# A change to a kernel

A Trainium2 kernel in raw Bass. Each change is traced through the code before it is run; then its result is given, and at the end why.

## The inputs

The reference program's inputs, by name, type and shape:

~~~text
L0_attn_hidden_states: float32 [8, 256, 128]
L0_attn_conv_w: float32 [128, 4]
L0_attn_Wq: float32 [128, 64]
L0_attn_Wk: float32 [128, 64]
L0_attn_Wv: float32 [128, 128]
L0_attn_Wb: float32 [128, 4]
L0_attn_Wg: float32 [128, 128]
L0_attn_norm_w: float32 [32]
L0_attn_Wo: float32 [128, 128]
L0_ffn_Wq: float32 [16, 64, 128]
L0_ffn_Wk: float32 [16, 64, 128]
L0_ffn_Wv: float32 [8, 64, 128]
L0_ffn_Ws: float32 [16, 8, 128]
L0_ffn_Wd: float32 [16, 8, 128]
L0_ffn_Wo: float32 [8, 128, 64]
~~~

## The kernel

This version passes the check below. Parts that the changes do not touch are left out, as marked.

~~~python
import concourse.bass as bass
from concourse import mybir
from contextlib import ExitStack
F32 = mybir.dt.float32
F32R = mybir.dt.float32r
ALU = mybir.AluOpType
ACT = mybir.ActivationFunctionType
X = mybir.AxisListType.X
B, L, C = 8, 256, 128
P = 128
NT = L // P
H, DH, E = 16, 64, 8
NQ, NL = 4, 32
DV1 = DH + 1
NPAIR = H * DH // P
HD, DK, DV, CH = 4, 16, 32, 64
DP = 32
LEVELS = 6
NEG_BIG = -3.0e38
CONSTS, MASKS = 17, 1
EPS = 1e-5
SETUP_JOBS = [("Wg", 1), ("Wv", 0), ("Wqk0", 4), ("Wqk1", 5), ("Wqk2", 4), ("Wqk3", 5), ("Wo", 4)]
NG, GH = 4, 4
BETWEEN = {0: ["v", "mT1", "blocks"], 1: ["xT", "aT"], 2: ["low", "gate", "pv0"], 3: [("qk", 0), "omix1"],
           4: [("qk", 2)], 5: [("shift", 1), ("qk", 4)], 6: [("shift", 3), ("qk", 6)], 7: [("shift", 5), ("qk", 7), "vmix0"], 8: [("shift", 7)]}
AFTER = {2: [("top", 0), "omix0", "pv1", ("top", 1)], 3: [("top", 2), ("qk", 1)],
         4: [("shift", 0), ("top", 3), "mix", "res", ("qk", 3)],
         5: [("shift", 2), "pvT", ("qk", 5)], 6: ["mT0", ("shift", 4)],
         7: [("shift", 6), "vmix1"], 8: ["vmix2", "vmix3", "stats", "denT", "weights", "normalize"]}
STAGE_OF = {"denT": "attend", "weights": "attend", "blocks": "output", "aT": "output", "res": "output", "mT1": "attend", "v": "attend", "stats": "norm", "normalize": "norm"}
STAGE_OF.update({f"omix{j}": "output" for j in range(2)})
FFN_ORDER = []
for k in range(9):
    if k < 8:
        FFN_ORDER.append(("attend", ("scores", k)))
    FFN_ORDER += [(STAGE_OF.get(what, "front"), what) for what in BETWEEN.get(k, ())]
    if k and k % 2 == 0:
        FFN_ORDER.append(("attend", ("values", k // 2 - 1)))
    FFN_ORDER += [(STAGE_OF.get(what, "front"), what) for what in AFTER.get(k, ())]
FFN_BANKS, side = {}, 0
for stage, what in FFN_ORDER:
    name, c = what if isinstance(what, tuple) else (what, None)
    if what in ("mT0", "mT1", "xT", "gate", "pv0", "pv1", "res", "denT") or name == "qk" or name[1:4] == "mix":
        FFN_BANKS[what] = [(f"qk{c}" if name == "qk" else what, side)]
        side = 1 - side
    elif name == "shift":
        FFN_BANKS[what] = [(f"S{h}", 2 + h % 2) for h in (2 * c, 2 * c + 1)]
    elif name == "scores":
        FFN_BANKS[what] = [(f"ST{c}{t}", 4 + t) for t in range(NT)]
    elif name == "values":
        FFN_BANKS[what] = [(f"at{c}", 6)] + ([("den", 7)] if c == 0 else [])
def ffn_jobs(stages):
    return [job for stage, what in FFN_ORDER if stage in stages for job in FFN_BANKS.get(what, ())]
INVERSE = [(w, k, t) for k in range(1, LEVELS)
           for w, t in ([("T", 0), ("T", 1), ("U", 0), ("V", 0), ("U", 1), ("V", 1)] if k < LEVELS - 1 else
                        [("T", 0), ("T", 1), ("V", 0), ("V", 1)])]
SCAN_AT = {1: ["S1"], 2: ["ws1"], 3: ["S2"], 4: ["ws2"], 6: ["S3"], 7: ["ws3"], 8: ["out"],
           9: ["square"], 13: ["gate"], 15: ["turn"], 17: ["residual"]}
FRONT_AT = {3: ["norms"], 5: ["beta"], 10: ["keys"], 12: ["gates"], 14: ["tq"], 16: ["gram00", "gram01"], 17: ["gram02", "gram03"],
            19: ["X0_0"], 20: ["gram10", "gram11"], 22: ["gram12", "gram13"], 24: ["X0_1"]}
PRE_AT = {8: ["stats"], 10: ["normalize"], 13: ["xT"], 15: ["conv3", "conv2"], 18: ["conv1", "conv0"], 20: ["silu"], 26: ["proj0"]}
DELTA_ORDER = [("scan", "start")]
for g, group in enumerate(INVERSE):
    DELTA_ORDER += [("inverse", group)] + [("scan", w) for w in SCAN_AT.get(g, ())] + [("front", w) for w in FRONT_AT.get(g, ())]
    DELTA_ORDER += [("pre", w) for w in PRE_AT.get(g, ())]
DELTA_ORDER += [("inverse", "WT"), ("pre", "proj1"), ("inverse", "Uv")]
DELTA_BANKS = {"S1": [("S1", 4)], "ws1": [("ws1", 5)], "S2": [("S2", 4)], "ws2": [("ws2", 5)], "S3": [("S3", 4)],
               "ws3": [("ws3", 5)], "out": [("o0", 5), ("o1", 4)], "turn": [("yT", 5)], "residual": [("fin", 4)],
               "WT": [("WT0", 5), ("WT1", 0)], "Uv": [("Uv", 4)], "xT": [("xT", 6)], "proj0": [("proj0", 7)], "proj1": [("proj1", 6)],
               "tq": [("tq0", 7), ("tq1", 6)]}
DELTA_BANKS.update({f"gram{t}{h}": [(f"gram{t}{h}", 7 - h % 2)] for t in range(NT) for h in range(HD)})
DELTA_BANKS.update({(w, k, t): [(f"{w}{k}{t}", {"T": t, "U": 2, "V": 3}[w])] for w, k, t in INVERSE})
DELTA_BANKS["V", LEVELS - 1, 1] = [(f"V{LEVELS - 1}1", 2)]
def delta_jobs(stages, tag):
    return [(name + tag, b) for stage, step in DELTA_ORDER if stage in stages for name, b in DELTA_BANKS.get(step, ())]
def parts(order, marks):
    steps, taken, out = [what for _, what in order], set(), []
    for mark, extra in marks:
        part = set(steps[:steps.index(mark) + 1]) - taken
        taken |= part
        out.append((part, list(extra)))
    return out + [(set(steps) - taken, [])]
FIRST_INPUTS = {"xT", "low", "gate", "pv0", "pv1", ("top", 0), ("top", 1)}
LAST_ATTENTION = parts(FFN_ORDER, [(("scores", 0), [("pre", "stats")]), (("scores", 1), [("pre", "normalize")]), (("values", 0), [("pre", "xT")]),
                                   (("scores", 3), [("pre", "conv3"), ("pre", "conv2")]), ("omix1", [("pre", "conv1"), ("pre", "conv0")]),
                                   (("scores", 4), [("pre", "silu")]), (("values", 1), [("pre", "proj0"), ("pre", "proj1"), ("front", "norms")]),
                                   (("scores", 5), [("front", "beta"), ("front", "keys"), ("front", "gates"), ("next", "stats")]),
                                   (("scores", 6), [("front", "tq"), ("next", "normalize")]), (("values", 2), [("front", "gram00"), ("front", "gram01"), ("next", "xT")]),
                                   (("scores", 7), [("front", "gram02"), ("front", "gram03"), ("front", "X0_0"), ("next", "conv3"), ("next", "conv2")]),
                                   (("shift", 7), [("front", "gram10"), ("front", "gram11"), ("next", "conv1"), ("next", "conv0")]),
                                   (("values", 3), [("front", "gram12"), ("front", "gram13"), ("next", "silu")]),
                                   ("weights", [("front", "X0_1"), ("next", "proj0"), ("next", "proj1")])])
FIRST_INVERSE = parts(DELTA_ORDER, [(INVERSE[1], ["blocks", "aT"]), (INVERSE[5], ["omix0"]), (INVERSE[8], ["omix1"]), (INVERSE[11], ["res"])])
LAST_INVERSE = parts(DELTA_ORDER, [(INVERSE[0], ["stats"]), (INVERSE[1], ["normalize"]), (INVERSE[3], ["xT"]), (INVERSE[4], ["low", "gate"]),
                                   (INVERSE[7], ["pv0"]), (INVERSE[8], [("top", 0)]),
                                   (INVERSE[10], ["pv1", "pvT", ("top", 1)]), (INVERSE[12], [("qk", 0)]), (INVERSE[14], [("top", 2)]),
                                   (INVERSE[16], [("qk", 1)]), (INVERSE[17], [("top", 3)]), (INVERSE[20], [("qk", 2)]), (INVERSE[24], [("qk", 3)])])
EARLY = set().union(*(extra for _, extra in LAST_INVERSE)) - {"stats", "normalize"}
EARLY_BANKS = [("xT", 6), ("gate", 7), ("pv0", 6), ("pv1", 7), ("qk0", 6), ("qk1", 7), ("qk2", 6), ("qk3", 7)]
LAST_SCAN = parts(DELTA_ORDER, [("S1", [("shift", 0)]), ("ws1", [("qk", 4)]), ("S2", [("shift", 1)]), ("ws2", [("qk", 5)]),
                               ("S3", [("shift", 2)]), ("ws3", [("qk", 6), ("shift", 3)]), ("out", ["mT0", ("shift", 4)]),
                               ("square", []), ("gate", [("shift", 5), ("qk", 7)]), ("turn", ["mix", ("shift", 6)])])
FRONT_REST = {what for _, what in FFN_ORDER} - EARLY - set().union(*(extra for _, extra in LAST_SCAN))
class Chain:
    def __init__(self, eng, sem):
        self.eng, self.sem, self.n = eng, sem, 0
    def link(self, ins):
        self.n += 1
        ins.then_inc(self.sem, 1)
        self.eng.wait_ge(self.sem, self.n)
class Jobs:
    def __init__(self, jobs, base, times):
        self.base, self.per, self.at = dict(base), {b: 0 for b in range(8)}, {}
        for name, bank in jobs:
            self.at[name] = (bank, self.per[bank])
            self.per[bank] += 1
        self.end = {b: base[b] + times * self.per[b] for b in range(8)}
    def bank(self, name):
        return self.at[name][0]
    def begin(self, b, i):
        return i * self.per[b] + self.base[b]
    def before(self, name, i):
        bank, k = self.at[name]
        return i * self.per[bank] + (self.base[bank] + k)
    def done(self, name, i):
        bank, k = self.at[name]
        return i * self.per[bank] + (self.base[bank] + k + 1)
def build(nc, hid, conv_w, dWq, dWk, dWv, dWb, dWg, norm_w, dWo, fWq, fWk, fWv, fWs, fWd, fWo, out):
    with ExitStack() as ctx:
        def sb(name, shape, dt=F32):
            return ctx.enter_context(nc.sbuf_tensor(name, shape, dt))
        def sem(name):
            return ctx.enter_context(nc.semaphore(name))
# ... lines 134 to 157 left out
        xT = sb("xT", [P, L])
        xTh = sb("xTh", [P, L], F32R)
        xTl = sb("xTl", [P, L], F32R)
        gate = sb("gate", [P, 64, E])
# ... lines 162 to 168 left out
        mix = sb("mix", [P, H, NT, E, 2])
        mixT = sb("mixT", [P, H, NL])
        pv = sb("pv", [P, NT, E, DH])
        pvT = sb("pvT", [P, NL, DH])
# ... lines 173 to 175 left out
        negm = sb("negm", [P, NT, P])
        nmT = sb("nmT", [P, 2, L], F32R)
        sel = sb("sel", [P, NPAIR, P], F32R)
        PT = sb("PT", [P, 8, NT, L])
# ... lines 180 to 187 left out
        aT = sb("aT", [P, NL, DH])
# ... lines 189 to 194 left out
        TT = sb("TT", [P, NT, HD, CH])
        with nc.sbuf_tensor("qkh", [P, NPAIR, 2, L], F32R) as qkh, nc.sbuf_tensor("qkl", [P, NPAIR, 2, L], F32R) as qkl:
# ... lines 197 to 199 left out
        def over(tensor, at, *shape):
            n = 1
            for m in shape:
                n *= m
            names = "abcd"[:len(shape)]
            return tensor[:, at:at + n].rearrange(f"p ({' '.join(names)}) -> p {' '.join(names)}", **dict(zip(names, shape)))
# ... lines 206 to 220 left out
        WT = over(f_bdo, 1024, L)
        WT_by_chunk = over(f_bdo, 1024, NT, 2, CH)
        Uv = over(f_bdo, 1280, NT, P)
        U = over(f_bdo, 1536, NT, P)
        St = over(f_PT, 1536, 4, P)
        NPR = 2 * HD * DK + 2 * HD * DV + HD
# ... lines 227 to 249 left out
        bank = [ctx.enter_context(nc.psum_tensor(f"bank{b}", [P, 512], F32)) for b in range(8)]
# ... lines 251 to 259 left out
        const_done = sem("const_done")
        W_hi = sem("W_hi")
        dve_step = sem("dve_step")
        pool_step = sem("pool_step")
        var_ready = sem("var_ready")
        rstd_ready = sem("rstd_ready")
        xn_ready = sem("xn_ready")
        xlo_ready = sem("xlo_ready")
        egate_ready = sem("egate_ready")
        mixT_ready = sem("mixT_ready")
        bdv_ready = sem("bdv_ready")
        pvT_in = sem("pvT_in")
        vmix_done = sem("vmix_done")
        qkhi_ready = sem("qkhi_ready")
        v_ready = sem("v_ready")
        maskT_ready = sem("maskT_ready")
        maskP_in = sem("maskP_in")
        den_ready = sem("den_ready")
        bdo_ready = sem("bdo_ready")
        aT_ready = sem("aT_ready")
        masks_done = sem("masks_done")
        dw_in = sem("dw_in")
        conv_ready = sem("conv_ready")
        hexp_ready = sem("hexp_ready")
        hT_ready = sem("hT_ready")
        ss_ready = sem("ss_ready")
        rn_ready = sem("rn_ready")
        gexp_ready = sem("gexp_ready")
        qkp_ready = sem("qkp_ready")
        X0_ready = sem("X0_ready")
        U_ready = sem("U_ready")
        tiles_begun = sem("tiles_begun")
        ms_ready = sem("ms_ready")
        rr_ready = sem("rr_ready")
        y_ready = sem("y_ready")
        stored = sem("stored")
        base = {b: 0 for b in range(8)}
        setup = Jobs(SETUP_JOBS, base, 1)
        def ffn_phase(base, early=()):
            phase = [Jobs([job for job in ffn_jobs(("front",)) if job[0] not in early], base, 1)]
            last = ((("output",), 1),) if early else ()
            for stages, times in ((("attend", "front"), 1), (("attend", "front", "output"), B - 2), (("attend", "output"), 1)) + last:
                phase.append(Jobs(ffn_jobs(stages), phase[-1].end, times))
            return phase
        ffn = [ffn_phase(setup.end)]
        side_jobs, side = [], 2
        for _, extras in LAST_ATTENTION:
            for stage, what in extras:
                for name, _ in DELTA_BANKS.get(what, ()):
                    side_jobs.append((name + ("n" if stage == "next" else ""), side))
                    side = 5 - side
        delta = [Jobs(side_jobs, ffn[0][-1].end, 1)]
        first_jobs = []
        for delta_part, ffn_part in FIRST_INVERSE:
            first_jobs += [job for stage, what in DELTA_ORDER if stage != "scan" and what in delta_part for job in DELTA_BANKS.get(what, ())]
            first_jobs += [job for what in ffn_part for job in FFN_BANKS.get(what, ())]
        delta.append(Jobs(first_jobs, delta[-1].end, 1))
        for k in range(1, B - 1):
            stages = ("inverse", "scan", "front", "pre") if k + 2 < B else ("inverse", "scan", "front")
            delta.append(Jobs(delta_jobs(stages, ""), delta[-1].end, 1))
        delta.append(Jobs(delta_jobs(("inverse", "scan"), "") + EARLY_BANKS, delta[-1].end, 1))
        delta.append(Jobs(delta_jobs(("scan",), ""), delta[-1].end, 1))
        ffn.append(ffn_phase(delta[-1].end, [name for name, _ in EARLY_BANKS]))
        def layer(eng, ffn_turns, delta_turn, chain=None, setup_first=None, setup_rest=None, before_delta=None, before_keys=None, before_inverse=None):
            def ffn_until_last(phase, turn):
                jobs = ffn[phase]
                turn(jobs[1], 0, 2, 1, 0, None)
                for i in range(B - 3):
                    turn(jobs[2], i, i + 3, i + 2, i + 1, i)
                turn(jobs[2], B - 3, None, B - 1, B - 2, B - 3)
            turn = ffn_turns[0]
            turn(ffn[0][0], 0, 0, None, None, None)
            if setup_first:
                setup_first()
            turn(ffn[0][0], 0, None, 0, None, None, FIRST_INPUTS)
            if setup_rest:
                setup_rest()
            turn(ffn[0][0], 0, 1, 0, None, None, {what for _, what in FFN_ORDER} - FIRST_INPUTS)
            ffn_until_last(0, turn)
            if before_delta:
                before_delta()
            for ffn_part, front_part in LAST_ATTENTION:
# ... lines 342 to 365 left out
        CREDIT = {b: 0 if b < 2 else 1 for b in range(8)}
        def turn(eng, jobs, name, i):
            b = jobs.bank(name)
            n = jobs.before(name, i) + CREDIT[b]
            if isinstance(n, int) and n == 0:
                return
            eng.wait_ge(free[b], n)
        def filled(eng, jobs, name, i):
            eng.wait_ge(full[jobs.bank(name)], jobs.done(name, i))
        def moved(eng, jobs, name, i):
            b = jobs.bank(name)
            eng.wait_ge(free[b], jobs.done(name, i) + CREDIT[b])
        def all_moved(eng, jobs, names, i, but=None):
            last = {}
            for name in sorted(names, key=lambda name: jobs.at[name][1]):
                last[jobs.bank(name)] = name
            for b, name in last.items():
                if b != but:
                    moved(eng, jobs, name, i)
        def group(j):
            return slice(8 * (j // 2) + j % 2, 8 * (j // 2) + 8, 2)
        def chunk(c):
            return slice(CH * c, CH * c + CH)
        def heads(h):
            return slice(DH * (h % 2), DH * (h % 2) + DH)
        block = ctx.enter_context(nc.Block())
        @block.sync
        def _(sp):
# ... lines 394 to 404 left out
            sp.dma_start(dWo_sb[:, :], dWo).then_inc(dw_in, 16)
            def ffn_turn(phase):
                def turn_of(jobs, i, norm, front, attend, output, part=None):
                    for stage, what in FFN_ORDER:
                        if part is not None and what not in part:
# ... lines 410 to 417 left out
                        elif front is not None and what == "pvT":
# ... lines 419 to 422 left out
                            for n_e in range(NT * E):
                                sp.dma_start(pvT[2 * n_e::32, :, :], pv[:, n_e // E, n_e % E, :]).then_inc(pvT_in, 16)
                return turn_of
            layer(sp, (ffn_turn(0), ffn_turn(1)), lambda *turn, **more: None)
# ... lines 427 to 433 left out
        def _(pool):
# ... lines 435 to 437 left out
            pool.affine_select(out=ident[:, :], in_=ident[:, :], compare_op=ALU.not_equal, fill=1.0,
                               base=0, pattern=[[-1, P]], channel_multiplier=1).then_inc(ident_ready, 1)
            def constants():
                for e in range(E):
                    pool.memset(tie[:, e:e + 1], float(E - e)).then_inc(const_done, 1)
                pool.memset(pvT[:, :, :], 0.0).then_inc(const_done, 1)
                pool.memset(mix[:, :, :, :, :], 0.0).then_inc(const_done, 1)
                step.link(pool.memset(ones[:, :, :], 0.0))
                for g in range(NG):
# ... lines 447 to 468 left out
            def masks():
                pool.wait_ge(ident_ready, 1)
                def keep(ap, base, pattern, channel):
                    step.link(pool.affine_select(out=ap, in_=ap, compare_op=ALU.is_ge, fill=0.0, base=base, pattern=pattern,
                                                 channel_multiplier=channel))
# ... lines 474 to 499 left out
            def delta_turn(jobs, i, tag, inverse, scan, front, s, part=None, pre=None):
                AA, XX = AA_of[1 - s], XX_of[1 - s]
                for stage, what in DELTA_ORDER:
                    if part is not None and what not in part:
                        continue
                    if stage == "pre" and pre is not None and what == "stats":
                        pool.wait_ge(var_ready, pre + (B + 1))
                        pool.tensor_tensor(rstd[:, :], vare[:, :], neg_half16[:, 0:NT], ALU.pow).then_inc(rstd_ready, 1)
                    if stage == "front" and front is not None:
# ... lines 509 to 512 left out
                    if stage == "scan" and scan is not None and what == "square":
                        pool.wait_ge(ms_ready, scan + 1)
                        pool.tensor_tensor(rr[:, :, :], ms[:, :, :], neg_half16[:, 0:NT * HD].rearrange("p (n g) -> p n g", n=NT),
                                           ALU.pow).then_inc(rr_ready, 1)
            def ffn_turn(phase):
                def turn_of(jobs, i, norm, front, attend, output, part=None):
                    for stage, what in FFN_ORDER:
                        if part is not None and what not in part:
                            continue
                        if norm is not None and what == "stats":
                            pool.wait_ge(var_ready, norm + (2 * phase * B + 1))
                            pool.tensor_tensor(rstd[:, :], vare[:, :], neg_half16[:, 0:NT], ALU.pow).then_inc(rstd_ready, 1)
                        elif stage == "front" and front is not None:
                            if what == "mix":
                                pool.wait_ge(mixT_ready, front + (phase * B + 1))
                                for j in range(0, NL, 8):
                                    pool.tensor_tensor(mix_rows[:, j:j + 8, :, :],
# ... lines 530 to 532 left out
                        elif output is not None and what == "blocks":
                            pool.wait_ge(maskP_in, 16 * GH * (output + (phase * B + 1)))
                            for j in range(0, NL, 8):
                                pool.tensor_tensor(bdo[:, j:j + 8, :, :],
# ... lines 537 to 542 left out
        def _(dve):
# ... lines 544 to 546 left out
            def setup_first():
                dve.wait_ge(const_done, CONSTS)
                dve.wait_ge(ident_ready, 1)
            def setup_rest():
                for j in range(4):
                    b = setup.bank(f"Wqk{j}")
                    dve.wait_ge(W_hi, j + 1)
                    dve.tensor_tensor(Wl[:, group(j), :], bank[b][:, :].rearrange("p (n c) -> p n c", c=P),
                                      Wh[:, group(j), :].bitcast(F32), ALU.subtract).then_inc(free[b], 1)
                dve.wait_ge(hid_in, 16)
            def layer_stats(i):
                for t in range(NT):
                    last = dve.bn_stats(stat[:, t, :], x[:, bass.ds(i * NT + t, 1), :].rearrange("p a c -> p (a c)"))
                step.link(last)
                dve.tensor_tensor(mv[:, :, 0], stat[:, :, 1], stat[:, :, 4], ALU.add)
                dve.tensor_tensor(mv[:, :, 1], stat[:, :, 1], stat[:, :, 4], ALU.subtract)
                step.link(dve.tensor_tensor(mv[:, :, 2], stat[:, :, 2], stat[:, :, 5], ALU.add))
                dve.tensor_scalar(mean[:, :], mv[:, :, 0], 0.5, None, ALU.mult)
                dve.scalar_tensor_tensor(mv[:, :, 3], mv[:, :, 1], 0.25, mv[:, :, 1], ALU.mult, ALU.mult)
                step.link(dve.tensor_scalar(mv[:, :, 2], mv[:, :, 2], 1.0 / C, EPS, ALU.mult, ALU.add))
                dve.tensor_tensor(vare[:, :], mv[:, :, 2], mv[:, :, 3], ALU.add).then_inc(var_ready, 1)
            def normalize(i, ln, to):
                dve.wait_ge(rstd_ready, ln + 1)
                for t in range(NT):
                    dve.tensor_scalar(to[:, t, :], x[:, bass.ds(i * NT + t, 1), :].rearrange("p a c -> p (a c)"),
                                      mean[:, t:t + 1], rstd[:, t:t + 1], ALU.subtract, ALU.mult).then_inc(xn_ready, 1)
            def delta_turn(jobs, i, tag, inverse, scan, front, s, part=None, pre=None):
                qk_w, v_w = 2 * HD * DK, HD * DV
                def heads_over(ap, width):
                    return ap.unsqueeze(3).to_broadcast([P, NT, HD, width])
                def by_head(ap, width):
                    return ap.rearrange("p n (h d) -> p n h d", d=width)
                def pre_step(what):
# ... lines 580 to 594 left out
                    elif what == "silu":
                        dve.wait_ge(hexp_ready, pre + 1)
                        dve.scalar_tensor_tensor(hT[:, :], hexp[:, :], 1.0, hacc[:, :], ALU.add, ALU.mult).then_inc(hT_ready, 1)
                def front_step(what):
# ... lines 599 to 613 left out
                    elif what == "keys":
                        dve.wait_ge(rn_ready, front + 1)
                        for w, at, g in ((2, 0, 0), (0, HD * DK, HD)):
                            step.link(dve.tensor_tensor(qkp[:, :, w, :, 0:DK], by_head(pr[:, :, at:at + HD * DK], DK),
                                                        heads_over(rn[:, :, g:g + HD], DK), ALU.mult))
                        dve.tensor_tensor(qkp[:, :, 1, :, 0:DK], qkp[:, :, 0, :, 0:DK], heads_over(beta, DK), ALU.mult).then_inc(qkp_ready, 1)
                    elif what == "gates":
                        dve.tensor_tensor(by_head(vb[:, :, :], DV), by_head(pr[:, :, qk_w:qk_w + v_w], DV), heads_over(beta, DV), ALU.mult)
# ... lines 622 to 669 left out
                for stage, what in DELTA_ORDER:
                    if part is not None and what not in part:
                        continue
                    if stage == "inverse" and inverse is not None and what[0] == "T":
# ... lines 674 to 676 left out
                        dve.tensor_tensor(TT[:, t, :, :], bank[jobs.bank(job)][:, 0:HD * CH].rearrange("p (h t) -> p h t", h=HD),
                                          own_mlev[:, k - 1, :].unsqueeze(1).to_broadcast([P, HD, CH]),
                                          ALU.mult).then_inc(free[jobs.bank(job)], 1)
                    elif stage == "scan" and scan is not None:
                        scan_step(what)
# ... lines 682 to 685 left out
                if inverse is not None and (part is None or "Uv" in part):
                    moved(dve, jobs, f"Uv{tag}", i)
            def ffn_turn(phase):
                def turn_of(jobs, i, norm, front, attend, output, part=None):
                    n = None if front is None else front + phase * B
                    def groups(ap):
                        return ap.unsqueeze(2).to_broadcast([P, 64, E])
# ... lines 693 to 712 left out
                    def value_mix():
                        dve.wait_ge(egate_ready, n + 1)
                        for t in range(NT):
                            last = dve.scalar_tensor_tensor(mix[:, :, t, :, 0], egate[:, t, :, :], 1.0, mask_of[n % 2][:, t, 0, :, :], ALU.add, ALU.mult)
                        step.link(last)
                        dve.transpose(mixT[:, :, :], mix[:, :, :, :, :].rearrange("p h n e x -> p h (n e x)")).then_inc(mixT_ready, 1)
                    def low_part(c):
                        b = jobs.bank(f"qk{c}")
                        dve.wait_ge(qkhi_ready, NPAIR * n + (c + 1))
                        dve.tensor_tensor(qkl[:, c, :, :], bank[b][:, :].rearrange("p (a t) -> p a t", a=2),
                                          qkh[:, c, :, :].bitcast(F32), ALU.subtract).then_inc(free[b], 1)
                    def head_max(h):
                        b = jobs.bank(f"S{h}")
                        filled(dve, jobs, f"S{h}", i)
                        dve.tensor_reduce(negm[:, :, DH * (h % 2) + h // 2], bank[b][:, :].rearrange("p (n j) -> p n j", n=NT),
                                          X, ALU.max, negate=True).then_inc(free[b], 1)
                    def front_step(what):
                        name, c = what if isinstance(what, tuple) else (what, None)
                        if what == "low":
                            moved(dve, jobs, "xT", i)
                            dve.tensor_tensor(xTl[:, :], xT[:, :], xTh[:, :].bitcast(F32), ALU.subtract).then_inc(xlo_ready, 1)
                        elif name == "top":
                            top_two(c)
# ... lines 736 to 742 left out
                    def output_weights():
                        b = jobs.bank("denT")
                        filled(dve, jobs, "denT", i)
                        step.link(dve.reciprocal(rden[:, :].rearrange("p (n g j) -> p n g j", n=NT, g=NG),
                                                 bank[b][:, 0:L].rearrange("p (n j c) -> p n c j", n=NT, j=GH)[:, :, 0:NG, :]))
                        dve.sem_inc(free[b], 1)
                        step.link(dve.tensor_tensor(maskw[:, :, :].rearrange("p e (n h) -> p n h e", n=NT), mask_of[attend % 2][:, :, 1, :, :],
                                                    rden[:, :].rearrange("p (n h) -> p n h", n=NT).unsqueeze(3).to_broadcast([P, NT, H, E]),
                                                    ALU.mult))
                        dve.transpose(maskT[:, :, :], maskw[:, :, :]).then_inc(maskT_ready, 1)
                    def output_step(what):
                        if what == "aT":
                            for half in range(2):
                                last = dve.transpose(aT[:, :, 32 * half:32 * half + 32], attnT[:, half, :, :])
                            last.then_inc(aT_ready, 1)
                        elif what == "res":
                            xi = x[:, bass.ds(output * NT, NT), :]
                            filled(dve, jobs, "res", i)
                            dve.scalar_tensor_tensor(xi, bank[jobs.bank("res")][:, 0:NT * C].rearrange("p (n c) -> p n c", c=C),
                                                     0.5, xi, ALU.mult, ALU.add).then_inc(free[jobs.bank("res")], 1)
                    for stage, what in FFN_ORDER:
                        if part is not None and what not in part:
# ... lines 765 to 782 left out
            def past_zeros():
                dve.wait_ge(masks_done, MASKS)
                dve.wait_ge(dw_in, 8 * 16)
                step.link(dve.tensor_scalar(normw[:, :], normw[:, :], 0.5, None, ALU.mult))
            def odd_zeros():
                step.link(dve.memset(qkp_of[1][:, :, :, :, DK:DP], 0.0))
            def even_zeros():
                step.link(dve.memset(qkp_of[0][:, :, :, :, DK:DP], 0.0))
                step.link(dve.memset(St[:, 0, :], 0.0))
# ... lines 792 to 794 left out
        def _(act):
# ... lines 796 to 798 left out
            def setup_first():
                filled(act, setup, "Wg", 0)
                act.activation(WgT[:, :], bank[1][:, 0:2 * P], ACT.Copy).then_inc(free[1], 1)
                filled(act, setup, "Wv", 0)
                act.activation(WvT[:, :], bank[0][:, :], ACT.Copy).then_inc(free[0], 1)
            def setup_rest():
                for j in range(4):
                    filled(act, setup, f"Wqk{j}", 0)
                    act.activation(Wh[:, group(j), :], bank[setup.bank(f"Wqk{j}")][:, :].rearrange("p (n c) -> p n c", c=P),
                                   ACT.Copy).then_inc(W_hi, 1)
                filled(act, setup, "Wo", 0)
                act.activation(WoT[:, :, :], bank[setup.bank("Wo")][:, :].rearrange("p (n c) -> p n c", c=P),
                               ACT.Copy).then_inc(free[setup.bank("Wo")], 1)
            def ffn_turn(phase):
                def turn_of(jobs, i, norm, front, attend, output, part=None):
                    def read(name):
                        filled(act, jobs, name, i)
                        return bank[jobs.bank(name)]
                    def freeing(name):
                        return free[jobs.bank(name)]
                    def probabilities(c):
                        if c >= 4:
                            filled(act, jobs, f"at{c // 2 - 2}", i)
                        slot = 2 * c % 8
                        for a in range(2):
                            act.activation(PT[:, slot + a, :, :], read(f"ST{c}{a}")[:, :].rearrange("p (t i) -> p t i", t=NT),
                                           ACT.Exp, scale=DH ** -0.5).then_inc(freeing(f"ST{c}{a}"), 1)
                    def attn_out(g):
                        o = read(f"at{g}")
                        for half in range(2):
                            last = act.activation(attnT[:, half, :, :].rearrange("p l (q n g) -> p n q l g", q=NQ, n=NT)[:, :, :, :, g],
                                                  o[:, L * half:L * half + L].rearrange("p (n q l) -> p n q l", n=NT, q=NQ), ACT.Copy)
                        last.then_inc(freeing(f"at{g}"), 1)
                        if g == NG - 1:
                            act.activation(den[:, :], read("den")[:, 0:L], ACT.Copy).then_inc(den_ready, 1)
                    def high_part(c):
                        act.activation(qkh[:, c, :, :], read(f"qk{c}")[:, :].rearrange("p (a t) -> p a t", a=2),
                                       ACT.Copy).then_inc(qkhi_ready, 1)
                    def expert_values(t):
                        act.activation(pv[:, t, :, :], read(f"pv{t}")[:, :].rearrange("p (e d) -> p e d", d=DH),
                                       ACT.Copy).then_inc(freeing(f"pv{t}"), 1)
                    def front_step(what):
                        name, c = what if isinstance(what, tuple) else (what, None)
                        if what == "xT":
                            act.activation(xT[:, :], read("xT")[:, 0:L], ACT.Copy)
                            act.activation(xTh[:, :], read("xT")[:, 0:L], ACT.Copy).then_inc(freeing("xT"), 1)
                        elif what == "gate":
                            act.activation(gate[:, :, :], read("gate")[:, :].rearrange("p (g e) -> p g e", e=E),
                                           ACT.Copy).then_inc(freeing("gate"), 1)
                            moved(act, jobs, "gate", i)
                            act.activation(egate[:, :, :, :], gate[:, :, :].rearrange("p (n s h) e -> p n s (h e)", n=NT, s=2)[:, :, 0, :],
# ... lines 850 to 860 left out
                    def maxima(half):
                        act.activation(nmT[:, half, :], read(f"mT{half}")[:, 0:L], ACT.Copy).then_inc(freeing(f"mT{half}"), 1)
                    for stage, what in FFN_ORDER:
# ... lines 864 to 868 left out
                        elif stage == "attend" and attend is not None:
# ... lines 870 to 873 left out
                            elif name == "values":
                                if c == 0 and output is not None:
                                    act.wait_ge(aT_ready, output + (phase * B + 1))
                                attn_out(c)
                        elif output is not None and name[0:4] == "omix":
# ... lines 879 to 886 left out
                return turn_of
            def delta_turn(jobs, i, tag, inverse, scan, front, s, part=None, pre=None):
                XX, qkT = XX_of[s], qkT_of[1 - s]
                def out_of(job):
                    filled(act, jobs, job + tag, i)
                    return bank[jobs.bank(job + tag)]
                def freeing(job):
                    return free[jobs.bank(job + tag)]
                for stage, what in DELTA_ORDER:
                    if part is not None and what not in part:
                        continue
                    if stage == "inverse" and inverse is not None:
                        if what[0] in ("U", "V") and what != "Uv":
                            (w, k, t), job = what, f"{what[0]}{what[1]}{what[2]}"
                            act.activation(XX[:, HD * t:HD * t + HD, 0 if w == "U" else 1, :],
                                           out_of(job)[:, 0:HD * CH].rearrange("p (h t) -> p h t", h=HD), ACT.Copy).then_inc(freeing(job), 1)
                        elif what == "WT":
                            for c in range(2):
# ... lines 905 to 914 left out
                    elif stage == "pre" and pre is not None:
                        if what == "xT":
                            act.activation(xpad[:, 3:3 + L], out_of("xT")[:, 0:L], ACT.Copy).then_inc(freeing("xT"), 1)
                        elif what == "conv0":
                            act.wait_ge(conv_ready, pre + 1)
                            act.activation(hexp[:, :], hacc[:, :], ACT.Tanh, scale=0.5).then_inc(hexp_ready, 1)
                        elif what in ("proj0", "proj1"):
                            act.activation(pr[:, int(what[4]), :], out_of(what)[:, 0:NPR], ACT.Copy, scale=0.5).then_inc(freeing(what), 1)
                    elif stage == "front" and front is not None:
# ... lines 924 to 931 left out
                        elif what == "tq":
                            for t in range(NT):
                                act.activation(qkT[:, t, :, :].rearrange("p w t -> p (w t)"), out_of(f"tq{t}")[:, 0:3 * P],
                                               ACT.Copy).then_inc(freeing(f"tq{t}"), 1)
            layer(act, (ffn_turn(0), ffn_turn(1)), delta_turn, None, setup_first, setup_rest)
        @block.tensor
        def _(pe):
            pe.wait_ge(ident_ready, 1)
            def weights_turned(job, source, at, n):
                turn(pe, setup, job, 0)
                b = setup.bank(job)
                for k in range(n):
                    last = pe.transpose(bank[b][:, P * k:P * k + P], source[:, at + k, :], ident[:, :])
                last.then_inc(full[b], 1)
            def setup_first():
                pe.wait_ge(Wg_in, 2 * 16)
                weights_turned("Wg", wst, 20, 2)
                pe.wait_ge(Wv_in, 16)
                weights_turned("Wv", wst, 16, 4)
                pe.wait_ge(const_done, CONSTS)
            def setup_rest():
                pe.wait_ge(Wqk_in, 2 * 16)
                for j in range(4):
                    weights_turned(f"Wqk{j}", wst, NPAIR * (j % 2) + 4 * (j // 2), 4)
                pe.wait_ge(Wo_in, 16)
                weights_turned("Wo", wo_pairs, 0, 4)
                moved(pe, setup, "Wqk2", 0)
                moved(pe, setup, "Wqk3", 0)
            def ffn_turn(phase):
                def turn_of(jobs, i, norm, front, attend, output, part=None):
                    def out_of(name):
                        turn(pe, jobs, name, i)
                        return bank[jobs.bank(name)]
                    def done(last, name):
                        last.then_inc(full[jobs.bank(name)], 1)
                    def inputs_turned():
                        o = out_of("xT")
                        pe.wait_ge(xn_ready, 2 * front + (4 * phase * B + 2))
                        for t in range(NT):
                            last = pe.transpose(o[:, P * t:P * t + P], xf[:, t, :], ident[:, :])
                        done(last, "xT")
                    def gates():
                        moved(pe, jobs, "xT", i)
                        o = out_of("gate")
                        for t in range(NT):
                            last = pe.matmul(o[:, 2 * P * t:2 * P * t + 2 * P], xT[:, P * t:P * t + P], WgT[:, :], start=True, stop=True)
                        done(last, "gate")
                    def expert_values(t):
                        o = out_of(f"pv{t}")
                        done(pe.matmul(o[:, :], xT[:, P * t:P * t + P], WvT[:, :], start=True, stop=True), f"pv{t}")
                    def project(c):
                        o = out_of(f"qk{c}")
                        for a in range(2):
                            h, oa = 2 * c + a, o[:, L * a:L * a + L]
                            pe.matmul(oa, Wh[:, h, :], xTh[:, :], start=True, stop=False)
                            pe.matmul(oa, Wh[:, h, :], xTl[:, :], start=False, stop=False)
                            last = pe.matmul(oa, Wl[:, h, :], xTh[:, :], start=False, stop=True)
                        done(last, f"qk{c}")
                    def shift_scores(c):
                        o = [out_of(f"S{2 * c + a}") for a in range(2)]
                        for t in range(NT):
                            last = [pe.matmul(o[a][:, L * t:L * t + L], qkh[heads(a), c, 0, P * t:P * t + P], qkh[heads(a), c, 1, :],
                                              start=True, stop=True) for a in range(2)]
                        for a in range(2):
                            done(last[a], f"S{2 * c + a}")
                    def scores(c):
                        o = [out_of(f"ST{c}{a}") for a in range(2)]
                        for keys, queries in ((qkh, qkh), (qkh, qkl), (qkl, qkh)):
                            for t in range(NT):
                                for a in range(2):
                                    pe.matmul(o[a][:, L * t:L * t + L], keys[heads(a), c, 1, P * t:P * t + P], queries[heads(a), c, 0, :],
                                              start=keys is qkh and queries is qkh and t == 0, stop=False, skip_group_check=True)
                        last = [pe.matmul(o[a][:, :].rearrange("p (t i) -> p t i", t=NT), sel[heads(a), c, :],
                                          nmT[heads(a), c // 4, :].unsqueeze(1).to_broadcast([DH, NT, L]),
                                          start=False, stop=True, skip_group_check=True) for a in range(2)]
                        for a in range(2):
                            done(last[a], f"ST{c}{a}")
# ... lines 1009 to 1026 left out
                    def maxima_turned(half):
                        o = out_of(f"mT{half}")
                        for t in range(NT):
                            last = pe.transpose(o[:, P * t:P * t + P], negm[:, t, :], ident[:, :])
                        done(last, f"mT{half}")
# ... lines 1032 to 1117 left out
                def out_of(job):
                    turn(pe, jobs, job + tag, i)
                    return bank[jobs.bank(job + tag)]
                def done(last, job):
                    last.then_inc(full[jobs.bank(job + tag)], 1)
                def wait_moved(job):
                    moved(pe, jobs, job + tag, i)
# ... lines 1125 to 1202 left out
                def pre_step(what):
                    if what == "xT":
                        pe.wait_ge(xn_ready, 2 * pre + (2 * B + 2))
                        o = out_of("xT")
                        for t in range(NT):
                            last = pe.transpose(o[:, P * t:P * t + P], xn[:, t, :], ident[:, :])
                        done(last, "xT")
                    elif what in ("proj0", "proj1"):
                        pe.wait_ge(hT_ready, pre + 1)
                        t = int(what[4])
                        done(pe.matmul(out_of(what)[:, 0:NPR], hT[:, P * t:P * t + P], dW[:, :], start=True, stop=True), what)
# ... lines 1214 to 1246 left out
_INS = ["L0_attn_hidden_states", "L0_attn_conv_w", "L0_attn_Wq", "L0_attn_Wk", "L0_attn_Wv", "L0_attn_Wb", "L0_attn_Wg",
        "L0_attn_norm_w", "L0_attn_Wo", "L0_ffn_Wq", "L0_ffn_Wk", "L0_ffn_Wv", "L0_ffn_Ws", "L0_ffn_Wd", "L0_ffn_Wo"]
def kernel(**inputs):
# ... lines 1250 to 1254 left out
    for name in _INS:
        a = np.ascontiguousarray(inputs[name])
        arrays[name] = a
        args.append(nc.dram_tensor(name, a.shape, mybir.dt.from_np(a.dtype), kind="ExternalInput").ap())
    args.append(nc.dram_tensor("out", (B, L, C), F32, kind="ExternalOutput").ap())
# ... lines 1260 to 1263 left out
~~~

## The check

Each version is built for the chip and then run in the instruction-level simulator with its race detector on. The run must end, and the outputs must be finite and agree with the reference within bounds. A version can fail by a data race, a semaphore race, a deadlock, NaN or inf, wrong values, a read of memory that it has not written, or a refusal by the build. The simulator fills memory that was never written with NaN and refuses most reads of bytes that still belong to an earlier tile. The race detector takes semaphore waits and drains, with what follows from them, as order. Queue order serves between TensorE's matmuls and transposes, except in the row-tile case below; on another engine it does not order a compute instruction's write after an earlier compute instruction's read, whatever the distance. It also counts as data races, when nothing orders them, two engines on one PSUM bank and 32-partition quadrant, reads included; two matmuls from different row tiles of one tiling mode into one bank and quadrant; and two Pool instructions in which different Q7 cores both read or both write the same 16 partitions, the cores being counted from each operand's start partition. A wait on an engine's compute instruction covers its earlier compute instructions. Most reads of SBUF or PSUM bytes last written under another tensor's name are refused, padding included.

## Change 1, to the kernel above

~~~diff
--- before.py
+++ after.py
@@ -21,22 +21,15 @@
 EPS = 1e-5
 SETUP_JOBS = [("Wg", 1), ("Wv", 0), ("Wqk0", 4), ("Wqk1", 5), ("Wqk2", 4), ("Wqk3", 5), ("Wo", 4)]
 NG, GH = 4, 4
-BETWEEN = {0: ["v", "mT1", "blocks"], 1: ["xT", "aT"], 2: ["low", "gate", "pv0"], 3: [("qk", 0), "omix1"],
-           4: [("qk", 2)], 5: [("shift", 1), ("qk", 4)], 6: [("shift", 3), ("qk", 6)], 7: [("shift", 5), ("qk", 7), "vmix0"], 8: [("shift", 7)]}
-AFTER = {2: [("top", 0), "omix0", "pv1", ("top", 1)], 3: [("top", 2), ("qk", 1)],
-         4: [("shift", 0), ("top", 3), "mix", "res", ("qk", 3)],
-         5: [("shift", 2), "pvT", ("qk", 5)], 6: ["mT0", ("shift", 4)],
-         7: [("shift", 6), "vmix1"], 8: ["vmix2", "vmix3", "stats", "denT", "weights", "normalize"]}
 STAGE_OF = {"denT": "attend", "weights": "attend", "blocks": "output", "aT": "output", "res": "output", "mT1": "attend", "v": "attend", "stats": "norm", "normalize": "norm"}
 STAGE_OF.update({f"omix{j}": "output" for j in range(2)})
-FFN_ORDER = []
-for k in range(9):
-    if k < 8:
-        FFN_ORDER.append(("attend", ("scores", k)))
-    FFN_ORDER += [(STAGE_OF.get(what, "front"), what) for what in BETWEEN.get(k, ())]
-    if k and k % 2 == 0:
-        FFN_ORDER.append(("attend", ("values", k // 2 - 1)))
-    FFN_ORDER += [(STAGE_OF.get(what, "front"), what) for what in AFTER.get(k, ())]
+ATTEND_STEPS = [("scores", 0), "v", "mT1", "blocks", ("scores", 1), "xT", ("scores", 2), "low", "aT", "gate", "pv0", ("scores", 3),
+                ("values", 0), ("top", 0), "pv1", "pvT", ("top", 1), "omix0", ("top", 2), ("qk", 0), ("qk", 1), ("values", 1),
+                ("top", 3), "mix", ("scores", 4), ("shift", 0), "omix1", ("scores", 5), ("shift", 1), ("qk", 2), ("qk", 3), "res",
+                ("values", 2), "stats", "normalize", ("scores", 6), ("shift", 2), ("qk", 4), ("scores", 7), ("shift", 3), ("qk", 5),
+                ("shift", 4), "vmix0", ("qk", 6), "mT0", ("shift", 5), ("qk", 7), ("values", 3), ("shift", 6), "vmix1", ("shift", 7),
+                "vmix2", "denT", "weights", "vmix3"]
+FFN_ORDER = [(STAGE_OF.get(what, "attend" if what[0] in ("scores", "values") else "front"), what) for what in ATTEND_STEPS]
 FFN_BANKS, side = {}, 0
 for stage, what in FFN_ORDER:
     name, c = what if isinstance(what, tuple) else (what, None)
@@ -46,11 +39,13 @@
     elif name == "shift":
         FFN_BANKS[what] = [(f"S{h}", 2 + h % 2) for h in (2 * c, 2 * c + 1)]
     elif name == "scores":
-        FFN_BANKS[what] = [(f"ST{c}{t}", 4 + t) for t in range(NT)]
+        FFN_BANKS[what] = [(f"ST{c}{a}", (2 if c in (1, 3) else 4) + a) for a in range(2)]
     elif name == "values":
         FFN_BANKS[what] = [(f"at{c}", 6)] + ([("den", 7)] if c == 0 else [])
 def ffn_jobs(stages):
     return [job for stage, what in FFN_ORDER if stage in stages for job in FFN_BANKS.get(what, ())]
+def without_side_banks(jobs):
+    return [(name, 4 + b % 2 if name[0:2] == "ST" else b) for name, b in jobs]
 INVERSE = [(w, k, t) for k in range(1, LEVELS)
            for w, t in ([("T", 0), ("T", 1), ("U", 0), ("V", 0), ("U", 1), ("V", 1)] if k < LEVELS - 1 else
                         [("T", 0), ("T", 1), ("V", 0), ("V", 1)])]
@@ -81,14 +76,14 @@
         out.append((part, list(extra)))
     return out + [(set(steps) - taken, [])]
 FIRST_INPUTS = {"xT", "low", "gate", "pv0", "pv1", ("top", 0), ("top", 1)}
-LAST_ATTENTION = parts(FFN_ORDER, [(("scores", 0), [("pre", "stats")]), (("scores", 1), [("pre", "normalize")]), (("values", 0), [("pre", "xT")]),
-                                   (("scores", 3), [("pre", "conv3"), ("pre", "conv2")]), ("omix1", [("pre", "conv1"), ("pre", "conv0")]),
-                                   (("scores", 4), [("pre", "silu")]), (("values", 1), [("pre", "proj0"), ("pre", "proj1"), ("front", "norms")]),
-                                   (("scores", 5), [("front", "beta"), ("front", "keys"), ("front", "gates"), ("next", "stats")]),
-                                   (("scores", 6), [("front", "tq"), ("next", "normalize")]), (("values", 2), [("front", "gram00"), ("front", "gram01"), ("next", "xT")]),
-                                   (("scores", 7), [("front", "gram02"), ("front", "gram03"), ("front", "X0_0"), ("next", "conv3"), ("next", "conv2")]),
-                                   (("shift", 7), [("front", "gram10"), ("front", "gram11"), ("next", "conv1"), ("next", "conv0")]),
-                                   (("values", 3), [("front", "gram12"), ("front", "gram13"), ("next", "silu")]),
+LAST_ATTENTION = parts(FFN_ORDER, [(("scores", 0), [("pre", "stats")]), (("scores", 1), [("pre", "normalize")]), (("scores", 2), [("pre", "xT")]),
+                                   (("scores", 3), [("pre", "conv3"), ("pre", "conv2")]), (("values", 0), [("pre", "conv1"), ("pre", "conv0")]),
+                                   ("omix0", [("pre", "silu")]), (("values", 1), [("pre", "proj0"), ("pre", "proj1"), ("front", "norms")]),
+                                   (("scores", 4), [("front", "beta"), ("front", "keys"), ("front", "gates"), ("next", "stats")]),
+                                   (("scores", 5), [("front", "tq"), ("next", "normalize")]), ("res", [("front", "gram00"), ("front", "gram01"), ("next", "xT")]),
+                                   (("values", 2), [("front", "gram02"), ("front", "gram03"), ("front", "X0_0"), ("next", "conv3"), ("next", "conv2")]),
+                                   (("scores", 6), [("front", "gram10"), ("front", "gram11"), ("next", "conv1"), ("next", "conv0")]),
+                                   (("scores", 7), [("front", "gram12"), ("front", "gram13"), ("next", "silu")]),
                                    ("weights", [("front", "X0_1"), ("next", "proj0"), ("next", "proj1")])])
 FIRST_INVERSE = parts(DELTA_ORDER, [(INVERSE[1], ["blocks", "aT"]), (INVERSE[5], ["omix0"]), (INVERSE[8], ["omix1"]), (INVERSE[11], ["res"])])
 LAST_INVERSE = parts(DELTA_ORDER, [(INVERSE[0], ["stats"]), (INVERSE[1], ["normalize"]), (INVERSE[3], ["xT"]), (INVERSE[4], ["low", "gate"]),
@@ -299,7 +294,8 @@
             phase = [Jobs([job for job in ffn_jobs(("front",)) if job[0] not in early], base, 1)]
             last = ((("output",), 1),) if early else ()
             for stages, times in ((("attend", "front"), 1), (("attend", "front", "output"), B - 2), (("attend", "output"), 1)) + last:
-                phase.append(Jobs(ffn_jobs(stages), phase[-1].end, times))
+                jobs = ffn_jobs(stages)
+                phase.append(Jobs(jobs if early or "front" in stages else without_side_banks(jobs), phase[-1].end, times))
             return phase
         ffn = [ffn_phase(setup.end)]
         side_jobs, side = [], 2
~~~

### Trace

1. The hunks, in the diff's order.
 - `BETWEEN`, `AFTER` and the loop are replaced by the literal `ATTEND_STEPS`.
 - `scores` jobs move: c = 1 and c = 3 now use banks 2 and 3, the others stay on 4 and 5.
 - `without_side_banks` maps ST jobs back to banks 4/5.
 - The marks of `LAST_ATTENTION` are rewritten, with the same extras in the same order.
 - `ffn_phase` applies `without_side_banks` to the stage set without "front" when `early` is empty.
 - `FIRST_INVERSE`, `LAST_INVERSE`, `EARLY_BANKS`, `LAST_SCAN` and the formula of `FRONT_REST` stay as they were.

2. Are all the steps still there? The new list has scores 0–7, values 0–3, top 0–3, qk 0–7, shift 0–7, omix0/1, vmix0–3, v, mT0, mT1, blocks, xT, low, aT, gate, pv0, pv1, pvT, mix, res, stats, normalize, denT and weights. None is dropped. The stage test `what[0] in ("scores", "values")` on a string looks at one letter, so "v" and "vmix0" do not match by accident. "v" is "attend" through `STAGE_OF`. This closes.

3. Banks dealt by `side`, by hand: mT1 0, xT 1, gate 0, pv0 1, pv1 0, omix0 1, qk0 0, qk1 1, omix1 0, qk2 1, qk3 0, res 1, qk4 0, qk5 1, vmix0 0, qk6 1, mT0 0, qk7 1, vmix1 0, vmix2 1, denT 0, vmix3 1. "mix" does not match `name[1:4] == "mix"`, since its slice is "ix". The old order had mT0 (`AFTER[6]`) before vmix0 (`BETWEEN[7]`). The new order has vmix0 before mT0, both on bank 0.

4. Do ST1 and ST3 collide with the S jobs on banks 2/3? In a turn with attend and front, bank 2 holds ST10, ST30, S0, S2, ..., S14. `Jobs` takes that order from `FFN_ORDER`, the order in which PE issues. `turn` waits on `free[2]`, incremented by ACT after each Exp and by DVE after each `head_max`. Every bank use starts after the previous evacuation, across engines too. The counts agree.

5. Do the side jobs of `delta[0]`, on banks 2 and 3, still start at the right count in the last attention of layer 0? `ffn[0][-1]` has stages ("attend", "output"); S jobs are front jobs, and `without_side_banks` sends ST11 to 4 + 3 % 2 = 5 and ST10 to 4. Banks 2 and 3 therefore have no job in that phase, and `delta[0]` starts at its end. In the second layer `early` is set and no side jobs share those banks. This is consistent.

6. The `LAST_ATTENTION` marks, in position order, are scores 0, 1, 2, 3, values 0, omix0, values 1, scores 4, 5, res, values 2, scores 6, 7, weights. Positions increase, so no part is empty. The extras keep their sequence, so the side banks alternate as before.

7. PT slots: `probabilities(c)` for c >= 4 waits for `at{c // 2 - 2}`. Scores 4 needs at0, and scores 6 and 7 need at1. Values 0 and values 1 both precede scores 4 on PE, so those waits can be met.

8. qkh reuse: qk c of the next batch must come after scores c of this batch. qk0 and qk1 follow scores 3; qk2 and qk3 follow scores 5; qk4 follows scores 6; qk5, qk6 and qk7 follow scores 7. ACT waits for `full` of the qk job, a PE instruction behind those scores matmuls, and a wait on an engine's compute instruction covers its earlier compute instructions.

9. negm: `maxima_turned` transposes all of `negm[:, t, :]`. Shift 4 now precedes mT0, so DVE's `head_max` of S8 and S9 may write columns 4 and 68 while PE reads. The printed function waits only through `turn` on bank 0. The call site is left out and may wait for more, and who evacuates vmix0 is left out too. A race here is possible but not shown.

10. Parts that split a Jobs order: is the issue order per bank still the Jobs order wherever a front is issued in pieces? The first front of layer 0 issues `FIRST_INPUTS`, then the rest. On bank 0 that is gate, pv0's neighbour pv1, then qk0 and on; on bank 1 xT, pv0, then qk1. These precede the rest in `FFN_ORDER`, so that split is in order.

11. The second layer's first front is split three ways. `EARLY` jobs have their own list, `EARLY_BANKS`. The remaining front jobs are `Jobs([job for job in ffn_jobs(("front",)) if job[0] not in early], base, 1)`, in `FFN_ORDER`. On bank 0 they are qk4 (k = 0), vmix0 (k = 1), mT0 (k = 2), vmix1 (k = 3). On bank 1 they are qk5, qk6, qk7, vmix2, vmix3.

12. Now the issue order. `LAST_SCAN` is unchanged: `("ws1", [("qk", 4)])`, `("ws2", [("qk", 5)])`, `("ws3", [("qk", 6), ("shift", 3)])`, `("out", ["mT0", ("shift", 4)])`, then qk7, mix and shift 6. vmix0 is in none of its lists nor in `LAST_INVERSE`, so it falls into `FRONT_REST`, which by its name and formula is what remains. The calls inside `layer` are left out, but mT0 is asked for at "out", before "mix" at "turn", and the remainder comes later.

13. PE at mT0: `out_of("mT0")` calls `turn`, with `jobs.before` = base + 2 and CREDIT[0] = 0. It waits for `free[0]` >= base + 2. Only qk4 of this phase has been evacuated from bank 0: base + 1. The scan jobs use banks 4 and 5, so they add nothing to `free[0]`. The next increment belongs to vmix0, whose matmul sits behind mT0 in PE's own stream. PE never reaches it.

14. Could vmix0 be issued before mT0 anyway? The mixing needs `mix`/`mixT`, and the "mix" step itself stands at the "turn" mark, after "out". Under the old order bank 0 or 1 held mT0 ahead of every vmix, so the split matched. The new order breaks that match. PE stays in the wait, ACT and DVE wait on PE, and the run cannot end.

15. Weighing: the stop at mT0 holds on every schedule and follows from the printed lists and counts. The negm overlap of step 9 comes earlier in the run, but rests on a call site that is left out; it is the rival. The forecast is that the kernel hangs at the start of the second feed-forward layer, with PE waiting for a bank turn that its own later work must give.

Verdict before the run: it deadlocks (chance of passing: 4 in 100).

### Result

The version failed with a data race.

~~~text
RaceCondition: Single-core race (core 0)
READ(negm) without proper synchronization with prior op WRITE(negm) which is DVE instruction #57, but this READ is only synchronized with DVE instructions through #56.
Prior Instruction I-955 : DVE TensorReduce wait:S[full2]>=5 out=[dt.float32@negm_set+4:[[256, 128], [128, 2]]] in=[dt.float32@bank2_set:[[512, 128], [256, 2], [1, 256]]] op=AluOpType.max axis=AxisListType.X negate=True  update:S[free2]++1
Current Instruction I-6039 :  PE Matmult wait:S[free0]>=7 out=[dt.float32@bank0_set:[[512, 128], [1, 128]]] in=[dt.float32@ident_set:[[128, 128], [1, 128]], dt.float32@negm_set:[[256, 128], [1, 128]]] start_tensor_calc=True stop_tensor_calc=True is_transpose=True tile_size=(128, 128) tile_position=(0, 0) 
~~~

## Trying a fix

Step 9's suspected fault: DVE #57 writes `negm_set+4`, S8's column, after `full2` >= 5; PE's mT0 transpose reads `negm` synchronized only through #56. `ATTEND_STEPS` must put "mT0" before `("shift", 4)`. Steps 11–13's bank mismatch also needs `("qk", 6)` before "mT0"; here "vmix0" goes after it.

~~~diff
--- before.py
+++ after.py
@@ -28,5 +28,5 @@
                 ("top", 3), "mix", ("scores", 4), ("shift", 0), "omix1", ("scores", 5), ("shift", 1), ("qk", 2), ("qk", 3), "res",
                 ("values", 2), "stats", "normalize", ("scores", 6), ("shift", 2), ("qk", 4), ("scores", 7), ("shift", 3), ("qk", 5),
-                ("shift", 4), "vmix0", ("qk", 6), "mT0", ("shift", 5), ("qk", 7), ("values", 3), ("shift", 6), "vmix1", ("shift", 7),
+                ("qk", 6), "mT0", ("shift", 4), "vmix0", ("shift", 5), ("qk", 7), ("values", 3), ("shift", 6), "vmix1", ("shift", 7),
                 "vmix2", "denT", "weights", "vmix3"]
 FFN_ORDER = [(STAGE_OF.get(what, "attend" if what[0] in ("scores", "values") else "front"), what) for what in ATTEND_STEPS]
~~~

S8's matmuls now follow mT0 on PE, so `filled` orders the DVE write after the read. In the second layer's first front, bank 0 holds qk4, qk6, vmix0, vmix1 and bank 1 qk5, mT0, qk7, vmix2, vmix3, which matches `LAST_SCAN` and its remainder. This removes the predicted deadlock too. The remaining risk is a hidden fault where left-out waits rely on the old step order; passing is likelier than not. Chance of passing: 69 in 100.

The patched version passed the check.

The patched version passed the check, not on a chip. Putting "mT0" before `("shift", 4)` cures the race; it gives up only the change's placing of shift 4 and vmix0 ahead of qk6 and mT0. The predicted second-layer hang was never run alone. The try's "must" is too strong for the race: a wait of PE at mT0 for the evacuations of S8 and S9 would also order the read after those writes, though it would leave the bank mismatch. Its "needs `("qk", 6)` before "mT0"" is too strong as well: "mT0", `("shift", 4)`, `("qk", 6)`, "vmix0" puts mT0 on bank 0 and qk6 on bank 1, also in `LAST_SCAN` order.

## Why change 1 failed

A read that takes the whole of `negm` needs a wait covering every earlier write into it; the message and the check give that rule. Before the change, `6: ["mT0", ("shift", 4)]` protected the pair: `head_max(8)` waits in `filled` for a PE increment behind the transposes. The change puts S8's matmuls ahead of the transposes, so that wait no longer orders the two.

Engines run unsynchronised on a chip too. Whether results suffer is unclear: only rows 4 and 68 of `nmT` half 0 are affected, and the lines that fill `sel`, which weighs them, are left out.

The trace in hindsight. Step 15 ranked wrongly: it put a second-layer hang first although it noted that the overlap "comes earlier in the run". Step 9 found the place but left it at "possible but not shown".

The old order would have decided more. PE issued mT0 before shift 4, so a wait at mT0 for S8 or S9 would have hung the passing kernel. The diff edits no line of PE's block, so likely no explicit wait there covered column 4. It does alter the bank turns: mT0 moves from bank 1, behind qk5, to bank 0, behind vmix0. An evacuation of vmix0 ordered after `head_max(8)` could have covered the write indirectly, and the message rules that cover out.

The hang of steps 11 to 14 recounts correctly on the printed lists, though the calls inside `layer` that issue the parts are left out; it is likely a second fault, later in the run than the race. No run met it. The patched version does not have it: its bank 0 and bank 1 lists follow `LAST_SCAN`, then `FRONT_REST`.

To carry over. When a reordering moves a write ahead of another engine's read whose operand takes in the written bytes, check that the reader's waits cover that write, directly or through what follows from them; a wait that would have hung the old order cannot be there unless the change itself brings it. Where both are likely, rank an early-layer race ahead of a later-layer hang.
